# A change to a kernel

A Trainium2 kernel in raw Bass. Each change is traced through the code before it is run; then its result is given, and at the end why.

## The inputs

From the reference program:

~~~python
kernel_name = 'mk_cond_resid_d1_seqx_r4_586c96'
~~~

The reference program's inputs, by name, type and shape:

~~~text
x: float32 [128, 64, 1024]
cond_512: float32 [128, 128]
L0_cond_weights: float32 [4, 64, 64, 3]
L0_cond_biases: float32 [4, 64]
L0_cond_mod_w: float32 [4, 64, 128]
L0_cond_mod_b: float32 [4, 64]
~~~

## The kernel

This version passes the check below. Parts that the changes do not touch are left out, as marked.

~~~python
from contextlib import ExitStack
import concourse.bass as bass
from concourse import mybir
ALU = mybir.AluOpType
ACT = mybir.ActivationFunctionType
F32 = mybir.dt.float32
F32R = mybir.dt.float32r
B = 128
C = 64
NG = 4
NGR = B // NG
NC = NG * C
Q = 2
NQ = B // Q
L2 = 512
HW = L2 // 2 + 2
XW = 3 * HW
FFA = (1, 2, 3)
PW = (2 * HW + XW, 2 * XW)
CHUNKS = [(0, 43), (43, 43), (86, 42)]
EC = 43
XR = 3
XH = 2
TR = 3
NP = 4
ND = 2
P2, P3 = 3, 2
EPS = 1e-8 * (C * 9)
WARM3 = 22
PROLOGUE = [(0, u) for u in range(7)] + [(1, 0), (1, 1)]
SLOTS = [[(2, 0), (2, 1)], [(1, 4), (1, 5), (1, 6)], [(2, 2)], [(2, 3)]]
FIRST = {0: [[(1, 2), (1, 3)], [(2, 0), (2, 1)], [(1, 4), (1, 5), (1, 6)], [(2, 2)]],
         1: [[(1, 3), (2, 0), (2, 1)]] + SLOTS[1:]}
def shared(b):
    return b % NG in FFA
def n_shared(b):
    return sum(shared(i) for i in range(b))
def n_plain(b):
    return b - n_shared(b)
def units_of(b):
    g, i = divmod(b, NG)
    return [(g + d, u) for d, u in FIRST.get(g, SLOTS)[i] if g + d < NGR]
def weights_at(b):
    return next((g for g, u in units_of(b) if u == 6), 0) if b >= 0 else 0
ORDER = PROLOGUE + [x for b in range(B) for x in units_of(b)]
PLACE = {x: n for n, x in enumerate(ORDER)}
def build(nc, xin, xe, cw, a2, b1, q3, ed, wt, mwt, bb, st, eye, out, oe):
    with ExitStack() as ctx:
        def sb(name, shape, dt=F32):
            return ctx.enter_context(nc.sbuf_tensor(name, shape, dt))
        def sem(name):
            return ctx.enter_context(nc.semaphore(name))
        X = sb("X", [128, XR, Q * XW])
        xh = sb("xh", [128, XH, Q * XW], F32R)
        xl = sb("xl", [128, XH, Q * XW], F32R)
        M = sb("M", [128, 2, 256])
        T = sb("T", [128, TR, Q, L2])
        Wf = sb("Wf", [128, 2, 5, 128])
        W = sb("W", [128, 2, 5, 2, 2, 2, 128], F32R)
        Vf = sb("Vf", [128, 2, 3, 128])
        V = sb("V", [128, 2, 2, 2, 2, 2, 128], F32R)
        Vx = sb("Vx", [128, 2, 2, 128], F32R)
        Gf = sb("Gf", [128, 2, 4, 128])
        Gh = sb("Gh", [128, 2, 4, 128], F32R)
        Gl = sb("Gl", [128, 2, 3, 128], F32R)
        Q2f = sb("Q2f", [128, 2, 3, 128])
        Q2h = sb("Q2h", [128, 2, 3, 128], F32R)
        Q2l = sb("Q2l", [128, 2, 2, 128], F32R)
        Q3f = sb("Q3f", [128, 2, 2, 128])
        Q3h = sb("Q3h", [128, 2, 2, 128], F32R)
        Q3l = sb("Q3l", [128, 2, 128], F32R)
        ID = sb("ID", [128, 2, 128])
        A2h = sb("A2h", [128, 512], F32R)
        A2l = sb("A2l", [128, 512], F32R)
        B1h = sb("B1h", [128, 6, 2, C], F32R)
        B1l = sb("B1l", [128, 6, 2, C], F32R)
        B1dh = sb("B1dh", [128, 3, 2, C], F32R)
        B1dl = sb("B1dl", [128, 3, 2, C], F32R)
        Ch = sb("Ch", [128, 4, 128], F32R)
        Cl = sb("Cl", [128, 4, 128], F32R)
        q3s = sb("q3s", [128, 2, C])
        E = sb("E", [128, 4, 3, 128])
        BB = sb("BB", [128, 2, 4])
        EYE = sb("EYE", [128, 256])
        S = sb("S", [128, 4, B])
        AA = sb("AA", [128, 4, B])
        DD = sb("DD", [128, 4, B])
        RR = sb("RR", [128, 4, B])
        tmp = sb("tmp", [128, 4, B])
        kt = sb("kt", [128, B])
        D10 = sb("D10", [128, B])
        D10c = sb("D10c", [128, B])
        D21 = sb("D21", [128, B])
        D32 = sb("D32", [128, B])
        inv3 = sb("inv3", [128, B])
        b0z = sb("b0z", [128, B])
        cv = sb("cv", [128, B])
        one = sb("one", [128, 1])
        A2f = sb("A2f", [128, 512])
        Cf = sb("Cf", [128, 4, 128])
        XE = sb("XE", [128, B, 8])
        EP = sb("EP", [128, B, 3])
        ZE = sb("ZE", [128, EC, 7])
        Y = sb("Y", [128, EC, 12])
        U = sb("U", [128, EC, 10])
        HH = sb("HH", [128, EC, 10])
        b1t = sb("b1t", [128, 4, C])
        XS = sb("XS", [128, EC, 8])
        XB = sb("XB", [128, EC, 7])
        r32 = lambda ap: ap.bitcast(F32)
        Tw = T[0:64].rearrange("p s q k -> p (s q k)")
        WT = Tw[:, 0:768].rearrange("p (l t m) -> p l t m", l=4, t=3)
        SQ = Tw[:, 768:2304].rearrange("p (l t m) -> p l t m", l=4, t=3)
        flat = lambda t, a, e: t[:].rearrange("p a b -> p (a b)")[:, a:e]
        flat3 = lambda t, a, e: t[:].rearrange("p a v b -> p (a v b)")[:, a:e]
        MW = flat3(Gf, 0, 512).rearrange("p (l m) -> p l m", l=4)
        ST = flat3(Gf, 512, 512 + B)
        EK = [EYE[:]] + [flat3(Wf, 256 * k, 256 * k + 256) for k in range(3)]
        WARM = xl[:, 1, 0:640]
        Y1 = flat(AA, 0, 11 * EC).rearrange("p (b n) -> p b n", n=11)
        Y2 = flat(RR, 0, 10 * EC).rearrange("p (b n) -> p b n", n=10)
        def psum(name):
            return ctx.enter_context(nc.psum_tensor(name, [128, 512], F32))
        po = [psum("po0"), psum("po1")]
        pg = [psum(f"pg{i}") for i in range(NP)]
        pe_ = psum("pe")
        pm = psum("pm")
        ps = pm
        pb = [po[0][:, 0:320].rearrange("p (i o) -> p i o", o=C), po[1][:, 0:384].rearrange("p (i o) -> p i o", o=C)]
        s_in = {n: sem("i_" + n) for n in ("mwt", "st", "bb", "wt", "q3", "a2", "cw", "b1", "ed", "xe", "eye", "mw2", "wt2")}
        s_x = [sem(f"x{i}") for i in range(XR)]
        s_st = [sem(f"st{i}") for i in range(TR)]
        s_w = [sem("w0"), sem("w1")]
        s_ab, s_xh, s_xl, s_mm, s_m = sem("ab"), sem("xh"), sem("xl"), sem("mm"), sem("m")
        s_vf, s_vh, s_vl, s_v = sem("vf"), sem("vh"), sem("vl"), [sem("v0"), sem("v1")]
        s_o, s_td, s_tf, s_oe = sem("o"), sem("td"), sem("tf"), sem("oe")
        s_c, s_ce = sem("c"), sem("ce")
        s_q3f, s_q3h, s_q3l = sem("q3f"), sem("q3h"), sem("q3l")
        s_q2h, s_q2l, s_gh, s_gl, s_wh, s_wl = (sem(n) for n in ("q2h", "q2l", "gh", "gl", "wh", "wl"))
        s_id = sem("id")
        s_e, s_ed = sem("e"), sem("ed")
        s_a2, s_cl, s_b1d = sem("a2l"), sem("cl"), sem("b1d")
        s_pp, s_ch, s_one, s_ms, s_sq, s_ss, s_sc, s_k0, s_b1, s_ek, s_bp, s_dm, s_wb = (
            sem(n) for n in ("pp", "ch", "one", "ms", "sq", "ss", "sc", "k0", "b1", "ek", "bp", "dm", "wb"))
        SC_S, SC_SQ2, SC_A2, SC_S1, SC_D32, SC_A, SC_K1, SC_D, SC_K2, SC_K3, SC_CV = range(1, 12)
        K_A2, K_C, K_B1, K_B1D = 1, 2, 3, 4
        def bc(ap, n):
            return ap.unsqueeze(2).to_broadcast([ap.shape[0], ap.shape[1], n])
        def bc2(ap, n):
            return ap.rearrange("p (a b) -> p a b", a=2).unsqueeze(2).to_broadcast([ap.shape[0], 2, n * C, 2])
        def split_mm(eng, o, wh_, wl_, rh, rl, first, last):
            eng.matmul(o, wh_, rh, start=first, stop=False)
            eng.matmul(o, wh_, rl, start=False, stop=False)
            return eng.matmul(o, wl_, rh, start=False, stop=last)
        def lone_mm(eng, o, wh_, wl_, r, first, last):
            eng.matmul(o, wh_, r, start=first, stop=False)
            return eng.matmul(o, wl_, r, start=False, stop=last)
        def lone_low(eng, h, f):
            return eng.tensor_tensor(h, f, r32(h), ALU.subtract)
        def xs(t, i, k):
            if k == 0:
                return t[:, i, 0:4 * HW].rearrange("p (q w) -> p q w", q=Q)
            return t[:, i, :].rearrange("p (q w) -> p q w", q=Q)
        def x_at(b):
            return (0, 2 * HW, 0, XW)[b % NG]
        gs = lambda ap, g: ap[:, g * NG:(g + 1) * NG]
        bank = lambda ap, v: ap[:, 0:256 * v].rearrange("p (a v m) -> p a v m", a=2, v=v)
        cols = lambda ap: ap.rearrange("p a (m b) -> p a m b", b=2) if len(ap.shape) == 3 else ap.rearrange(
            "p a v (m b) -> p a (v m) b", b=2)
        cnt = lambda g, u: PLACE[g, u] + 1
        q3b = lambda: q3s[:].rearrange("p v o -> p (v o)").unsqueeze(2).to_broadcast([128, 2 * C, 2])
        q3d = lambda g, a: D32[:, g * NG + 2 * a:g * NG + 2 * a + 2].unsqueeze(1).to_broadcast([128, 2 * C, 2])
        edge_at = {}
        for j in range(4 * len(CHUNKS)):
# ... lines 175 to 178 left out
        def _(sp):
            mw = mwt.rearrange("p (l m) -> p l m", l=4)
            w3 = wt.rearrange("p (l t m) -> p l t m", l=4, t=3)
            for n, dst, src in (("mw2", MW[:, 2:4], mw[:, 2:4]),
# ... lines 183 to 189 left out
                                ("cw", Cf[:], cw.rearrange("p (d m) -> p d m", d=4))):
                sp.dma_start(dst, src).then_inc(s_in[n], 16)
            def load(n):
                if n >= XR:
                    sp.wait_ge(s_xl, n - XR + 1)
                sp.dma_start(xs(X, n % XR, n % 2)[:, :, 0:2 * HW], xin[n * Q:(n + 1) * Q].rearrange("b p k -> p b k")
                             ).then_inc(s_x[n % XR], 16)
            def store(n):
                sp.wait_ge(s_tf, n_shared(Q * n + Q))
                if n % 2 == 0:
                    sp.wait_ge(s_td, n_plain(Q * n + Q))
                sp.dma_start(out[n * Q:(n + 1) * Q].rearrange("b p k -> p b k"), T[:, n % TR]
                             ).then_inc(s_st[n % TR], 16)
            def cross(g, part):
                w = r32(W[:, g % 2])
                a, e = (0, 2) if part == 0 else (2, 5)
                f = min(e, 4)
                sp.wait_ge(s_wh, 2 * g + part + 1)
                sp.wait_ge(s_wl, 2 * g + part + 1)
                sp.dma_start(w[hi, a:e, :, :, 1], w[lo, a:e, :, :, 0]).then_inc(s_w[g % 2], 16)
                sp.dma_start(w[lo, a + 1:f + 1, :, :, 1], w[hi, a:f, :, :, 0]).then_inc(s_w[g % 2], 16)
            def cross_pair(a):
                w = r32(W[:, 0]).rearrange("p v t a r m -> p (v t) a r m")
                s = s_wb if a else s_w[0]
                for part, (i, e, f) in enumerate(((0, 4, 4), (4, 10, 8))):
                    sp.wait_ge(s_wh, part + 1)
                    sp.wait_ge(s_wl, part + 1)
                    sp.dma_start(w[hi, i:e, a, 1], w[lo, i:e, a, 0]).then_inc(s, 16)
                    sp.dma_start(w[lo, i + 2:f + 2, a, 1], w[hi, i:f, a, 0]).then_inc(s, 16)
            def cross_sums(g):
                w, v = r32(W[:, g % 2]), r32(V[:, g % 2])
                sp.wait_ge(s_vh, 2 * g + 2)
                sp.wait_ge(s_vl, 2 * g + 2)
                sp.dma_start(v[hi, :, :, :, 1], v[lo, :, :, :, 0]).then_inc(s_v[g % 2], 16)
                sp.dma_start(v[lo, 0, :, :, 1], w[hi, 0, :, :, 0]).then_inc(s_v[g % 2], 16)
                sp.dma_start(v[lo, 1, :, :, 1], r32(Vx[hi])).then_inc(s_v[g % 2], 16)
            load(0)
            load(1)
            sp.dma_start(E[:], ed.rearrange("p (l t m) -> p l t m", l=4, t=3)).then_inc(s_in["ed"], 16)
            load(2)
            sp.dma_start(XE[:], xe).then_inc(s_in["xe"], 16)
            cross_pair(0)
            cross_pair(1)
            cross_sums(0)
            load(XR)
            for g in range(NGR):
                n = NG // Q * g
                if n:
                    store(n - 1)
                if n + 1 + XR < NQ:
                    load(n + 1 + XR)
                if g + 1 < NGR:
                    cross(g + 1, 0)
                    cross(g + 1, 1)
                store(n)
                if g + 1 < NGR:
                    cross_sums(g + 1)
                if n + 2 + XR < NQ:
                    load(n + 2 + XR)
                if g == NGR - 2:
                    sp.wait_ge(s_ed, 5 * len(CHUNKS))
                    sp.dma_start(oe, EP[:]).then_inc(s_oe, 16)
# ... lines 252 to 256 left out
        def _(pe):
            def conv(b):
                g, i = divmod(b, NG)
                n, q = divmod(b, Q)
                if i == 0:
# ... lines 262 to 266 left out
                if q == 0:
                    pe.wait_ge(s_xh, n + 1)
                    pe.wait_ge(s_xl, n + 1)
                def part(o, blocks, x):
                    for j, v in enumerate(blocks):
                        w = [(W[:, g % 2, v, t, i // 2] if v < 5 else V[:, g % 2, v - 5, t, i // 2]
                              ).rearrange("p r (o b) -> p (r o) b", b=2)[:, :, i % 2] for t in range(2)]
                        at = x_at(b) + x + j
                        m = split_mm(pe, o, w[0], w[1], *[t[:, n % XH, at:at + o.shape[1]] for t in (xh, xl)],
                                     j == 0, j == len(blocks) - 1)
                    return m
                def result_free():
                    if b >= 2:
                        if shared(b - 2):
                            pe.wait_ge(s_tf, n_shared(b - 1))
                        else:
                            pe.wait_ge(s_td, n_plain(b - 1))
                if not shared(b):
                    result_free()
                    part(po[b % 2][:, :], (0, 1, 2, 3, 4), 0).then_inc(s_o, 1)
                    return
                k = n_shared(b)
# ... lines 289 to 291 left out
                if k:
                    pe.wait_ge(s_m, k)
                part(pm[:, 0:256], (5, 6, 4), HW).then_inc(s_mm, 1)
                result_free()
                part(po[b % 2][:, 0:256], (0, 2, 4), 0)
                part(po[b % 2][:, 256:512], (1, 3), 2 * HW).then_inc(s_o, 1)
            def unit(g, u):
                n = PLACE[g, u]
                o = [bank(pg[n % NP], 1)[:, :, 0]] if u in (1, 6) else [bank(pg[n % NP], 2)[:, :, v] for v in range(2)]
                if n >= NP:
                    pe.wait_ge(s_ce, n - NP + 1)
                def a_(o, p, d, first, last):
                    w = [t[:, 256 * p + 128 * d:256 * p + 128 * d + 128] for t in (A2h, A2l)]
                    if p == 0:
                        return split_mm(pe, o, *w, Q3h[:, :, 0], Q3l[:], first, last)
                    return lone_mm(pe, o, *w, Q3h[:, :, 1], first, last)
                def b_(o, v, p, first, last):
                    if p < 2:
                        w = [t[:, 2 * v - p + 1].rearrange("p r i -> p (r i)") for t in (B1h, B1l)]
                        return split_mm(pe, o, *w, Q2h[:, :, p], Q2l[:, :, p], first, last)
                    w = [t[:, v - 1].rearrange("p r i -> p (r i)") for t in (B1dh, B1dl)]
                    return lone_mm(pe, o, *w, Q2h[:, :, 2], first, last)
                def c_(o, v, p, first, last):
                    d = v - p
                    if p < 3:
                        return split_mm(pe, o, Ch[:, d, :], Cl[:, d, :], Gh[:, :, p], Gl[:, :, p], first, last)
                    return lone_mm(pe, o, Ch[:, 2 + d, :], Cl[:, 2 + d, :], Gh[:, :, 3], first, last)
# ... lines 319 to 374 left out
            def warm(n, at):
                for _ in range(n):
                    pe.matmul(at[:, :], WARM[:, 0:128], WARM[:, 128:640], start=True, stop=True)
            def scales(l):
                return pe.matmul(ps[:, l * 128:l * 128 + 128], MW[:, l, :], ST, start=True, stop=True)
            def energy(l):
                at = (0, 1, P2, P3)[l]
                o = pe_[:, 0:128] if l == 2 else ps[:, at * 128:at * 128 + 128]
                for t in range(3):
                    m = pe.matmul(o, SQ[:, l, t], tmp[0:64, at, :], start=t == 0, stop=t == 2)
                return m
            def static_sums(d):
# ... lines 387 to 389 left out
                def add(c, i, n, rhs, first, last=False):
                    return pe.matmul(pb[d][:, i:i + n], EK[c][p, at], rhs, start=first, stop=last)
                end = x[:, 2:3].to_broadcast([64, 2, C]) if d else x[:, 2:3]
                end3 = x[:, 3:4].to_broadcast([64, 2, C]) if d else x[:, 3:4]
                n = 2 if d else 1
                add(0, 0, 2, x[:, 0:3:2], True)
                add(2, 2, 2, x[:, 0:3:2], False)
                add(0, 4, n, end, False)
                add(0, 3, 1, x[:, 0:1], False)
                add(2, 1, 2, x[:, 0:3:2], False)
                add(1, 1, 2, x[:, 1:4:2], False)
                add(3, 2, 2, x[:, 1:4:2], False)
                add(1, 3, 1, x[:, 1:2], False)
                return add(1, 4, n, end3, False, True)
            pe.wait_ge(s_dm, 1)
            warm(7, pg[3])
            pe.wait_ge(s_in["mw2"], 16)
            pe.wait_ge(s_in["st"], 16)
            scales(P2)
            scales(P3).then_inc(s_pp, 1)
            warm(3, pg[3])
            pe.wait_ge(s_sq, 1)
            pe.wait_ge(s_sc, SC_SQ2)
            energy(2).then_inc(s_pp, 1)
            pe.wait_ge(s_in["mwt"], 16)
            scales(0)
            scales(1).then_inc(s_pp, 1)
            pe.wait_ge(s_in["b1"], 16)
            pe.wait_ge(s_ek, 3)
            static_sums(0).then_inc(s_bp, 1)
            pe.wait_ge(s_sq, 2)
            pe.wait_ge(s_ss, 2)
            for l in (0, 1, 3):
                m = energy(l)
            m.then_inc(s_pp, 1)
            pe.wait_ge(s_a2, 1)
            for x in PROLOGUE[:2]:
                unit(*x)
            static_sums(1).then_inc(s_bp, 1)
            pe.wait_ge(s_b1, 1)
            for x in PROLOGUE[2:4]:
                unit(*x)
            pe.wait_ge(s_in["ed"], 16)
            pe.wait_ge(s_sc, SC_K1)
            for t in range(3):
                m = pe.matmul(pe_[0:64, 0:128], E[0:64, 1, t, 0:64], tmp[0:64, 0, :], start=t == 0, stop=t == 2)
            m.then_inc(s_pp, 1)
            warm(5, po[1])
            pe.wait_ge(s_cl, 1)
            def constant(l, k, at):
                pe.wait_ge(s_sc, at)
                for t in range(3):
                    m = pe.matmul(pe_[0:64, 0:128], WT[:, l, t], tmp[0:64, k, :], start=t == 0, stop=t == 2)
                m.then_inc(s_pp, 1)
            for x in PROLOGUE[4:7]:
                unit(*x)
            constant(2, 1, SC_K2)
            for x in PROLOGUE[7:]:
                unit(*x)
            constant(3, 3, SC_K3)
            warm(WARM3, po[1])
            conv(0)
            for b in range(B):
                for x in units_of(b):
                    unit(*x)
                if b and divmod(b - 1, NG) in edge_at:
                    edge(*edge_at[divmod(b - 1, NG)])
                if b:
                    conv(b)
        @block.scalar
        def _(act):
            for n, dst, src in (("st", ST, st), ("wt2", WT[:, 2], wt.rearrange("p (l t m) -> p l t m", l=4, t=3)[:, 2]),
                                ("eye", EYE[:], eye)):
                act.dma_start(dst, src).then_inc(s_in[n], 16)
            def x_high(n):
                act.wait_ge(s_ab, 2 * n + 2)
                if n >= XH:
                    act.wait_ge(s_o, Q * (n - XH + 1))
                w = PW[n % 2]
                act.copy(xh[:, n % XH, 0:w], X[:, n % XR, 0:w]).then_inc(s_xh, 1)
            def m_out(b):
                k = n_shared(b)
                act.wait_ge(s_mm, k + 1)
                if k >= 2:
                    act.wait_ge(s_tf, k - 1)
                act.activation(M[:, k % 2, :], pm[:, 0:256], ACT.Identity,
                               bias=cv[:, b:b + 1], scale=DD[:, P3, b:b + 1]).then_inc(s_m, 1)
            def sums_high(g):
                act.wait_ge(s_vf, g + 1)
                if g >= 2:
                    act.wait_ge(s_o, NG * (g - 1))
                act.copy(V[:, g % 2, :, 0, :, 0], Vf[:, :, 0:3:2].rearrange("p a s m -> p s a m")).then_inc(s_vh, 1)
                if g:
                    act.wait_ge(s_v[(g - 1) % 2], 16 * 3 * ((g - 1) // 2 + 1))
                act.copy(Vx[:, 0], Vf[:, :, 1]).then_inc(s_vh, 1)
            def t_out(b):
                n = b // Q
                act.wait_ge(s_o, b + 1)
                if n >= TR:
                    act.wait_ge(s_st[n % TR], 16 * (n // TR))
                act.activation(T[:, n % TR, b % Q], po[b % 2][:, :], ACT.Identity,
                               bias=cv[:, b:b + 1], scale=DD[:, P3, b:b + 1]).then_inc(s_td, 1)
            def q3_full(g):
                act.wait_ge(s_q3l, 2 * g)
                for a in range(2):
                    for i in range(2):
                        b = g * NG + 2 * a + i
                        m = act.activation(Q3f[:, a].rearrange("p v (o b) -> p (v o) b", b=2)[:, :, i],
                                           q3s[:].rearrange("p v o -> p (v o)"), ACT.Copy, scale=D32[:, b:b + 1])
                m.then_inc(s_q3f, 1)
            def q3_high(g):
                act.wait_ge(s_q3f, g + 1)
                if g:
                    act.wait_ge(s_c, cnt(g - 1, 1))
                act.copy(Q3h[:], Q3f[:]).then_inc(s_q3h, 1)
            def high(g, u):
                act.wait_ge(s_ce, cnt(g, u))
                if u < 2:
                    v = slice(0, 2) if u == 0 else slice(2, 3)
                    if g:
                        act.wait_ge(s_c, cnt(g - 1, 3))
                    act.copy(Q2h[:, :, v], Q2f[:, :, v]).then_inc(s_q2h, 1)
                elif u < 4:
                    v = slice(0, 2) if u == 2 else slice(2, 4)
                    if g:
                        act.wait_ge(s_c, cnt(g - 1, 6))
                    act.copy(Gh[:, :, v], Gf[:, :, v]).then_inc(s_gh, 1)
                else:
                    v = slice(0, 2) if u == 4 else slice(2, 5)
                    if g >= 2:
                        act.wait_ge(s_o, NG * (g - 1))
                    act.copy(W[:, g % 2, v, 0, :, 0].rearrange("p v a m -> p a v m"), Wf[:, :, v]).then_inc(s_wh, 1)
            act.wait_ge(s_one, 1)
            act.activation(one[:], one[:], ACT.Abs_reciprocal_sqrt)
            act.wait_ge(s_in["wt2"], 16)
            twice = lambda l: WT[:, l].unsqueeze(2).to_broadcast([64, 3, 2, C])
            pairs = lambda l: SQ[:, l].rearrange("p t (d m) -> p t d m", d=2)
            act.activation(pairs(2), twice(2), ACT.Square).then_inc(s_sq, 1)
            act.wait_ge(s_in["a2"], 16)
            act.copy(A2h[:], A2f[:]).then_inc(s_k0, 1)
            act.wait_ge(s_sc, SC_A2)
            act.activation(RR[:, P2, :], AA[:, P2, :], ACT.Abs_reciprocal_sqrt).then_inc(s_ss, 1)
            act.wait_ge(s_in["wt"], 32)
            for l in (0, 1):
                act.activation(pairs(l), twice(l), ACT.Square)
            act.activation(pairs(3), twice(3), ACT.Square).then_inc(s_sq, 1)
            act.wait_ge(s_sc, SC_S1)
            act.activation(tmp[:, 0:3], S[:, 0:3], ACT.Square).then_inc(s_ss, 1)
            act.wait_ge(s_in["cw"], 16)
            act.copy(Ch[:], Cf[:]).then_inc(s_k0, 1)
            q3_high(0)
            act.wait_ge(s_bp, 1)
            act.wait_ge(s_ms, 1)
            act.copy(B1h[:, 1:6, 0, :], pb[0])
            act.copy(B1h[:, 0:5, 1, :], pb[0]).then_inc(s_k0, 1)
            act.wait_ge(s_sc, SC_A)
            act.activation(RR[:, 0:3, :], AA[:, 0:3, :], ACT.Abs_reciprocal_sqrt).then_inc(s_ss, 1)
            high(0, 0)
            high(0, 1)
            act.wait_ge(s_bp, 2)
            act.copy(B1dh[:], pb[1].rearrange("p (i h) o -> p i h o", h=2)).then_inc(s_k0, 1)
            x_high(0)
            high(0, 2)
            high(0, 3)
            q3_high(1)
            high(0, 4)
            high(0, 6)
            sums_high(0)
            high(1, 0)
            high(1, 1)
            q3_high(2)
            for b in range(B):
                g, i = divmod(b, NG)
                if i == 0:
                    if b == 0:
                        x_high(1)
                    if b:
                        x_high(2 * g + 1)
                    for x in units_of(b):
                        high(*x)
                    if g + 3 < NGR and b:
                        q3_full(g + 3)
                        q3_high(g + 3)
                elif i == 1:
                    if b == 1:
                        act.wait_ge(s_sc, SC_CV)
                    t_out(b - 1)
                    for x in units_of(b):
                        if x[1] < 5:
                            high(*x)
                    m_out(b)
                    for x in units_of(b):
                        if x[1] == 6:
                            high(*x)
                    if b == 1:
                        q3_full(3)
                        q3_high(3)
                    if g + 1 < NGR and g:
                        x_high(2 * g + 2)
                elif i == 2:
                    if b == 2:
                        for x in units_of(b):
                            if x[1] != 5:
                                high(*x)
                    m_out(b)
                    if b == 2:
                        x_high(2)
                    if weights_at(b - 1):
                        sums_high(weights_at(b - 1))
                    if b > 2:
                        for x in units_of(b):
                            high(*x)
                else:
                    if b == 3:
                        sums_high(1)
                    for x in units_of(b):
                        high(*x)
                    m_out(b)
        @block.gpsimd
        def _(pool):
            pool.memset(r32(WARM), 1.0).then_inc(s_dm, 1)
            pool.memset(one[:], 1.0).then_inc(s_one, 1)
            for t in (B1h, B1l):
                pool.memset(r32(t[:, 0, 0, :]), 0.0)
                m = pool.memset(r32(t[:, 5, 1, :]), 0.0)
            m.then_inc(s_ms, 1)
            for d in range(2):
                pool.memset(r32(W[lo, d, 0, :, :, 1]), 0.0)
            for t in (ZE, Y, U, HH):
                m = pool.memset(t[:], 0.0)
            m.then_inc(s_ms, 1)
            pool.wait_ge(s_ms, 2)
            def x_parts(n):
                pool.wait_ge(s_x[n % XR], 16 * (n // XR + 1))
                x = xs(X, n % XR, 1) if n % 2 else X[:, n % XR, 2 * HW:2 * HW + XW].unsqueeze(1)
                pool.tensor_tensor(x[:, :, 2 * HW:3 * HW], x[:, :, 1:HW + 1], x[:, :, HW:2 * HW], ALU.subtract
                                   ).then_inc(s_ab, 1)
                pool.wait_ge(s_ab, 2 * n + 1)
                pool.tensor_tensor(x[:, :, 0:HW], x[:, :, 0:HW], x[:, :, HW:2 * HW], ALU.subtract).then_inc(s_ab, 1)
            def q3_full(g):
                if g:
                    pool.wait_ge(s_q3h, g)
                    pool.wait_ge(s_q3l, 2 * g)
                for a in range(2):
                    m = pool.tensor_tensor(Q3f[:, a].rearrange("p v (o b) -> p (v o) b", b=2), q3b(), q3d(g, a), ALU.mult)
                m.then_inc(s_q3f, 1)
            def q3_low(g):
                pool.wait_ge(s_q3h, g + 1)
                pool.tensor_tensor(Q3l[:], Q3f[:, :, 0], r32(Q3h[:, :, 0]), ALU.subtract).then_inc(s_q3l, 1)
                pool.wait_ge(s_q3l, 2 * g + 1)
                lone_low(pool, Q3h[hi, :, 1], Q3f[hi, :, 1]).then_inc(s_q3l, 1)
                pool.wait_ge(s_q3l, 2 * g + 2)
            def low(g, u):
                if u == 0:
                    pool.wait_ge(s_q2h, 2 * g + 1)
                    pool.tensor_tensor(Q2l[:], Q2f[:, :, 0:2], r32(Q2h[:, :, 0:2]), ALU.subtract).then_inc(s_q2l, 1)
                elif u == 1:
                    pool.wait_ge(s_q2h, 2 * g + 2)
                    pool.wait_ge(s_q2l, 2 * g + 1)
                    lone_low(pool, Q2h[hi, :, 2], Q2f[hi, :, 2]).then_inc(s_q2l, 1)
                    pool.wait_ge(s_q2l, 2 * g + 2)
                elif u == 2:
                    pool.wait_ge(s_gh, 2 * g + 1)
                    pool.tensor_tensor(Gl[:, :, 0:2], Gf[:, :, 0:2], r32(Gh[:, :, 0:2]), ALU.subtract).then_inc(s_gl, 1)
                elif u == 3:
                    pool.wait_ge(s_gh, 2 * g + 2)
                    pool.tensor_tensor(Gl[:, :, 2], Gf[:, :, 2], r32(Gh[:, :, 2]), ALU.subtract).then_inc(s_gl, 1)
                    pool.wait_ge(s_gl, 3 * g + 2)
                    lone_low(pool, Gh[hi, :, 3], Gf[hi, :, 3]).then_inc(s_gl, 1)
                    pool.wait_ge(s_gl, 3 * g + 3)
            def identity(g):
                if g:
                    pool.wait_ge(s_ce, cnt(g - 1, 5))
                pool.tensor_tensor(cols(ID[:]), EYE[:, 0:C].unsqueeze(1).unsqueeze(3).to_broadcast([128, 2, C, 2]),
                                   bc2(gs(inv3, g), 1), ALU.mult).then_inc(s_id, 1)
            pool.wait_ge(s_k0, K_C)
            pool.wait_ge(s_b1, 1)
            pool.tensor_tensor(Cl[:], Cf[:], r32(Ch[:]), ALU.subtract).then_inc(s_cl, 1)
            x_parts(0)
            pool.wait_ge(s_sc, SC_D)
            pool.wait_ge(s_in["eye"], 16)
            identity(0)
            q3_full(1)
            q3_low(1)
            q3_full(2)
            q3_low(2)
            pool.wait_ge(s_wl, 2)
            x_parts(1)
            for b in range(B):
                g, i = divmod(b, NG)
                if i == 0:
                    if b:
                        for x in units_of(b):
                            low(*x)
                    if g + 1 < NGR:
                        identity(g + 1)
                elif i == 1:
                    if b == 1:
                        for x in units_of(b):
                            low(*x)
                    if g + 1 < NGR:
                        x_parts(2 * g + 2)
                    if g + 3 < NGR:
                        q3_low(g + 3)
                    if g + 1 < NGR:
                        x_parts(2 * g + 3)
                elif i == 2:
                    for x in units_of(b):
                        if x[1] < 4:
                            low(*x)
                else:
                    for x in units_of(b):
                        low(*x)
        @block.vector
        def _(dve):
            chain = [0]
            def link(ins):
                chain[0] += 1
                ins.then_inc(s_ch, 1)
                dve.wait_ge(s_ch, chain[0])
            def reached(ins):
                ins.then_inc(s_sc, 1)
            tt = dve.tensor_tensor
            bias = lambda l: BB[:, 0, l:l + 1]
            def x_low(n):
                dve.wait_ge(s_xh, n + 1)
                w = PW[n % 2]
                tt(xl[:, n % XH, 0:w], X[:, n % XR, 0:w], r32(xh[:, n % XH, 0:w]), ALU.subtract).then_inc(s_xl, 1)
            def t_out(b):
                n, q = divmod(b, Q)
                k = n_shared(b)
                dve.wait_ge(s_m, k + 1)
                dve.wait_ge(s_o, b + 1)
                if n >= TR:
                    dve.wait_ge(s_st[n % TR], 16 * (n // TR))
                dve.scalar_tensor_tensor(out=T[:, n % TR, q].rearrange("p (e k) -> p e k", e=2),
                                         in0=po[b % 2][:, :].rearrange("p (e k) -> p e k", e=2),
                                         scalar=DD[:, P3, b:b + 1],
                                         in1=M[:, k % 2, :].unsqueeze(1).to_broadcast([128, 2, 256]),
                                         op0=ALU.mult, op1=ALU.add).then_inc(s_tf, 1)
            def full(g, u):
                n = PLACE[g, u]
                dve.wait_ge(s_c, n + 1)
                src = pg[n % NP]
                if u < 2:
                    if g:
                        dve.wait_ge(s_q2h, 2 * g - 1 + u)
                        dve.wait_ge(s_q2l, 2 * g - 1 + u)
                    if u == 0:
                        m = tt(cols(Q2f[:, :, 0:2]), cols(bank(src, 2)), bc2(gs(D21, g), 2), ALU.mult)
                    else:
                        m = tt(cols(Q2f[:, :, 2]), cols(bank(src, 1)), bc2(gs(D21, g), 1), ALU.mult)
                elif u < 4:
                    if g:
                        dve.wait_ge(s_gh, 2 * g - 3 + u)
                        dve.wait_ge(s_gl, 3 * g - 2 if u == 2 else 3 * g)
                    m = tt(cols(Gf[:, :, 2 * u - 4:2 * u - 2]), cols(bank(src, 2)), bc2(gs(D10c, g), 2), ALU.mult)
                elif u < 6:
                    if g:
                        dve.wait_ge(s_wh, 2 * g - 5 + u)
                    m = tt(cols(Wf[:, :, 2 * u - 8:2 * u - 6]), cols(bank(src, 2)), bc2(gs(S[:, 0], g), 2), ALU.mult)
                    if u == 5:
                        link(m)
                        dve.wait_ge(s_id, g + 1)
                        m = tt(Wf[lo, :, 2], Wf[lo, :, 2], ID[lo], ALU.add)
                else:
                    m = tt(cols(Wf[:, :, 4]), cols(bank(src, 1)), bc2(gs(S[:, 0], g), 1), ALU.mult)
                m.then_inc(s_ce, 1)
            def q2_low(g):
                dve.wait_ge(s_q2h, 2 * g + 1)
                tt(Q2l[:], Q2f[:, :, 0:2], r32(Q2h[:, :, 0:2]), ALU.subtract).then_inc(s_q2l, 1)
                dve.wait_ge(s_q2h, 2 * g + 2)
                lone_low(dve, Q2h[hi, :, 2], Q2f[hi, :, 2]).then_inc(s_q2l, 1)
            def g_low(g):
                dve.wait_ge(s_gh, 2 * g + 1)
                tt(Gl[:, :, 0:2], Gf[:, :, 0:2], r32(Gh[:, :, 0:2]), ALU.subtract).then_inc(s_gl, 1)
                dve.wait_ge(s_gh, 2 * g + 2)
                tt(Gl[:, :, 2], Gf[:, :, 2], r32(Gh[:, :, 2]), ALU.subtract).then_inc(s_gl, 1)
                lone_low(dve, Gh[hi, :, 3], Gf[hi, :, 3]).then_inc(s_gl, 1)
            def w_low(g, part):
                v = slice(0, 2) if part == 0 else slice(2, 5)
                dve.wait_ge(s_wh, 2 * g + part + 1)
                w = [W[:, g % 2, v, t, :, 0].rearrange("p v a m -> p a v m") for t in range(2)]
                tt(w[1], Wf[:, :, v], r32(w[0]), ALU.subtract).then_inc(s_wl, 1)
            def sums(g):
                dve.wait_ge(s_ce, cnt(g, 5))
                if g:
                    dve.wait_ge(s_vh, 2 * g)
                tt(Vf[:], Wf[:, :, 0:3], Wf[:, :, 1:4], ALU.add).then_inc(s_vf, 1)
            def sums_low(g):
                dve.wait_ge(s_vh, 2 * g + 1)
                tt(V[:, g % 2, :, 1, :, 0], Vf[:, :, 0:3:2].rearrange("p a s m -> p s a m"), r32(V[:, g % 2, :, 0, :, 0]),
                   ALU.subtract).then_inc(s_vl, 1)
                dve.wait_ge(s_vh, 2 * g + 2)
                tt(Vx[hi, 1], Vf[hi, :, 1], r32(Vx[hi, 0]), ALU.subtract).then_inc(s_vl, 1)
            def edge_in(c):
                a, n = CHUNKS[c]
                cs = slice(a, a + n)
                tt(XS[:, 0:n], XE[:, cs, :], bc(S[:, 0, cs], 8), ALU.mult).then_inc(s_ed, 1)
            def edge(c, k, part):
                a, n = CHUNKS[c]
                cs = slice(a, a + n)
                got = lambda f, w: pe_[:, f * n:(f + w) * n].rearrange("p (b n) -> p b n", n=w)
                y1, y2 = Y1[:, 0:n], Y2[:, 0:n]
                if part == 0:
                    dve.wait_ge(s_e, 4 * c + k + 1)
                    if k == 0:
# ... lines 797 to 806 left out
                    else:
                        v = y1[:, :, 0:3]
                        link(tt(v, got(0, 3), bc(DD[:, P3, cs], 3), ALU.mult))
                        dve.scalar_tensor_tensor(out=EP[:, cs], in0=v, scalar=bias(3), in1=XE[:, cs, 1:4],
                                                 op0=ALU.add, op1=ALU.add).then_inc(s_ed, 1)
                elif part == 1:
                    if k == 1:
                        link(tt(y1[:, :, 0:11], Y[:, 0:n, 1:12], Y[:, 0:n, 0:11], ALU.add))
# ... lines 815 to 828 left out
            def final():
                dve.wait_ge(s_pp, 7)
                link(tt(cv[lo], pe_[0:64, 0:128], DD[lo, P3, :], ALU.mult))
                link(dve.tensor_scalar(cv[lo], cv[lo], BB[lo, 0, 3:4], None, ALU.add))
                reached(dve.tensor_copy(cv[hi], cv[lo]))
            def edges_begin():
                link(tt(b0z[:], AA[:, 0], DD[:, 0], ALU.mult))
                tt(D10[:], DD[:, 0], DD[:, 1], ALU.mult)
                link(dve.tensor_scalar(b0z[:], b0z[:], bias(0), None, ALU.mult))
                dve.wait_ge(s_in["xe"], 16)
                dve.wait_ge(s_ms, 2)
                edge_in(0)
            def newton(l, t, also=None):
                link(tt(t, RR[:, l], AA[:, l], ALU.mult))
                if also:
                    tt(kt[:], RR[:, l], also[0], ALU.mult)
                link(dve.scalar_tensor_tensor(out=t, in0=t, scalar=-0.5, in1=RR[:, l], op0=ALU.mult, op1=ALU.mult))
                if also:
                    reached(dve.scalar_tensor_tensor(out=also[1], in0=t, scalar=1.5, in1=kt[:], op0=ALU.add, op1=ALU.mult))
                return dve.scalar_tensor_tensor(out=DD[:, l], in0=t, scalar=1.5, in1=RR[:, l], op0=ALU.add, op1=ALU.mult)
            psv = ps[:, :].rearrange("p (l b) -> p l b", l=4)
            dve.wait_ge(s_in["bb"], 16)
            dve.wait_ge(s_pp, 1)
            reached(tt(S[:, 2:4], psv[:, 2:4], bc(BB[:, 1, 2:4], B), ALU.add))
            dve.wait_ge(s_sc, SC_S)
            reached(tt(tmp[:, P2], S[:, P2], S[:, P2], ALU.mult))
            dve.wait_ge(s_in["eye"], 16)
            for k, c in enumerate((6.0, 15.0, 20.0)):
                dve.tensor_scalar(EK[k + 1], EYE[:], c, None, ALU.mult).then_inc(s_ek, 1)
            dve.wait_ge(s_pp, 2)
            reached(dve.tensor_scalar(AA[:, P2], pe_[:, 0:128], EPS, None, ALU.add))
            dve.wait_ge(s_pp, 3)
            reached(tt(S[:, 0:2], psv[:, 0:2], bc(BB[:, 1, 0:2], B), ALU.add))
            dve.wait_ge(s_sc, SC_S1)
            dve.wait_ge(s_ss, 1)
            link(newton(P2, tmp[:, P2], (S[:, P3], D32[:])))
            dve.wait_ge(s_sc, SC_D32)
            dve.wait_ge(s_in["q3"], 16)
            for a in range(2):
                m = tt(Q3f[:, a].rearrange("p v (o b) -> p (v o) b", b=2), q3b(), q3d(0, a), ALU.mult)
# ... lines 869 to 883 left out
            dve.wait_ge(s_k0, K_B1D)
            dve.wait_ge(s_sc, SC_A)
            dve.wait_ge(s_ss, 3)
            dve.wait_ge(s_k0, K_B1D)
# ... lines 888 to 890 left out
            reached(dve.scalar_tensor_tensor(out=D10c[:], in0=DD[:, 0], scalar=1.0 / 32.0, in1=DD[:, 1],
                                             op0=ALU.mult, op1=ALU.mult))
            reached(tt(inv3[:], AA[:, P3], DD[:, P3], ALU.mult))
            dve.wait_ge(s_sc, SC_K1)
            full(0, 2)
            full(0, 3)
# ... lines 897 to 917 left out
            for b in range(B):
                g, i = divmod(b, NG)
                if b == 4:
                    edges_begin()
                if b and shared(b - 1):
                    t_out(b - 1)
                if weights_at(b - 1):
                    sums(weights_at(b - 1))
                for x in units_of(b):
                    full(*x)
                    if x[1] == 6:
                        w_low(x[0], 0)
                        w_low(x[0], 1)
                if b == 0:
                    g_low(1)
                if weights_at(b - 1):
                    sums_low(weights_at(b - 1))
                if i == 2 and g + 1 < NGR:
                    x_low(2 * g + 2)
                if b == 1:
                    x_low(1)
                elif i == 0 and b:
                    x_low(2 * g + 1)
                for part, back in ((0, 1), (1, 2), (2, 6)):
                    if divmod(b - back, NG) in edge_at:
                        edge(*edge_at[divmod(b - back, NG)], part)
            t_out(B - 1)
def layouts(x, cond_512, w, bia, mw, mb):
    import numpy as np
    f = np.float32
    B, C, L = x.shape
# ... lines 949 to 986 left out
    out = dict(xin=xin, xe=xe, cw=cw.reshape(128, 512), a2=a2.reshape(128, 512), b1=b1.reshape(128, 4 * 64),
               q3=q3.reshape(128, 128), ed=ed.reshape(128, 12 * 128), wt=wt.reshape(64, 12 * 64),
               mwt=mwt.reshape(128, 512), bb=bb.reshape(128, 8), st=cond_512.T, eye=np.concatenate([np.eye(128, dtype=f), np.tile(np.eye(128, C, dtype=f), 2)], axis=1))
    return {k: np.ascontiguousarray(v) for k, v in out.items()}
_ORDER = ["xin", "xe", "cw", "a2", "b1", "q3", "ed", "wt", "mwt", "bb", "st", "eye"]
def kernel(x, cond_512, L0_cond_weights, L0_cond_biases, L0_cond_mod_w, L0_cond_mod_b):
# ... lines 993 to 999 left out
    args = [nc.dram_tensor(f"in_{n}", d[n].shape, F32, kind="ExternalInput").ap() for n in _ORDER]
    out = nc.dram_tensor("out_0", (B, 128, L2), F32, kind="ExternalOutput").ap()
    oe = nc.dram_tensor("out_1", (128, B, 3), F32, kind="ExternalOutput").ap()
# ... lines 1003 to 1012 left out
~~~

## The check

Each version is built for the chip and then run in the instruction-level simulator with its race detector on. The run must end, and the outputs must be finite and agree with the reference within bounds. A version can fail by a data race, a semaphore race, a deadlock, NaN or inf, wrong values, a read of memory that it has not written, or a refusal by the build. The simulator fills memory that was never written with NaN and refuses most reads of bytes that still belong to an earlier tile.

## Change 1, to the kernel above

~~~diff
--- before.py
+++ after.py
@@ -30,7 +30,9 @@
 PROLOGUE = [(0, u) for u in range(7)] + [(1, 0), (1, 1)]
 SLOTS = [[(2, 0), (2, 1)], [(1, 4), (1, 5), (1, 6)], [(2, 2)], [(2, 3)]]
 FIRST = {0: [[(1, 2), (1, 3)], [(2, 0), (2, 1)], [(1, 4), (1, 5), (1, 6)], [(2, 2)]],
-         1: [[(1, 3), (2, 0), (2, 1)]] + SLOTS[1:]}
+         1: [[(1, 3), (2, 0), (2, 1)]] + SLOTS[1:],
+         NGR - 3: [[(2, 0), (2, 1)], [(1, 4), (1, 5), (1, 6)], [(2, 2), (2, 3)], []],
+         NGR - 2: [[(1, 4), (1, 5), (1, 6)], [], [], []]}
 def shared(b):
     return b % NG in FFA
 def n_shared(b):
@@ -497,6 +499,13 @@
                         m = act.activation(Q3f[:, a].rearrange("p v (o b) -> p (v o) b", b=2)[:, :, i],
                                            q3s[:].rearrange("p v o -> p (v o)"), ACT.Copy, scale=D32[:, b:b + 1])
                 m.then_inc(s_q3f, 1)
+            def identity(g):
+                if g:
+                    act.wait_ge(s_ce, cnt(g - 1, 5))
+                for b in range(NG):
+                    m = act.activation(cols(ID[:])[:, b // 2, :, b % 2], EYE[:, 0:C], ACT.Copy,
+                                       scale=inv3[:, g * NG + b:g * NG + b + 1])
+                m.then_inc(s_id, 1)
             def q3_high(g):
                 act.wait_ge(s_q3f, g + 1)
                 if g:
@@ -551,6 +560,8 @@
             x_high(0)
             high(0, 2)
             high(0, 3)
+            act.wait_ge(s_sc, SC_D)
+            identity(0)
             q3_high(1)
             high(0, 4)
             high(0, 6)
@@ -558,52 +569,46 @@
             high(1, 0)
             high(1, 1)
             q3_high(2)
+            def highs(b, part):
+                for x in units_of(b):
+                    if x[1] in part:
+                        high(*x)
+            def sums_behind(b):
+                if weights_at(b - 1):
+                    sums_high(weights_at(b - 1))
             for b in range(B):
                 g, i = divmod(b, NG)
                 if i == 0:
-                    if b == 0:
-                        x_high(1)
-                    if b:
-                        x_high(2 * g + 1)
-                    for x in units_of(b):
-                        high(*x)
+                    x_high(2 * g + 1)
+                    highs(b, (0, 1, 2, 3, 4, 6))
                     if g + 3 < NGR and b:
                         q3_full(g + 3)
                         q3_high(g + 3)
+                    if g + 1 < NGR:
+                        identity(g + 1)
                 elif i == 1:
                     if b == 1:
                         act.wait_ge(s_sc, SC_CV)
                     t_out(b - 1)
-                    for x in units_of(b):
-                        if x[1] < 5:
-                            high(*x)
+                    highs(b, (0, 1, 4))
                     m_out(b)
-                    for x in units_of(b):
-                        if x[1] == 6:
-                            high(*x)
+                    highs(b, (6,))
+                    sums_behind(b)
                     if b == 1:
                         q3_full(3)
                         q3_high(3)
                     if g + 1 < NGR and g:
                         x_high(2 * g + 2)
                 elif i == 2:
-                    if b == 2:
-                        for x in units_of(b):
-                            if x[1] != 5:
-                                high(*x)
+                    highs(b, (4, 6))
                     m_out(b)
                     if b == 2:
                         x_high(2)
-                    if weights_at(b - 1):
-                        sums_high(weights_at(b - 1))
-                    if b > 2:
-                        for x in units_of(b):
-                            high(*x)
+                    sums_behind(b)
+                    highs(b, (2, 3))
                 else:
-                    if b == 3:
-                        sums_high(1)
-                    for x in units_of(b):
-                        high(*x)
+                    sums_behind(b)
+                    highs(b, (2, 3))
                     m_out(b)
         @block.gpsimd
         def _(pool):
@@ -657,18 +662,11 @@
                     pool.wait_ge(s_gl, 3 * g + 2)
                     lone_low(pool, Gh[hi, :, 3], Gf[hi, :, 3]).then_inc(s_gl, 1)
                     pool.wait_ge(s_gl, 3 * g + 3)
-            def identity(g):
-                if g:
-                    pool.wait_ge(s_ce, cnt(g - 1, 5))
-                pool.tensor_tensor(cols(ID[:]), EYE[:, 0:C].unsqueeze(1).unsqueeze(3).to_broadcast([128, 2, C, 2]),
-                                   bc2(gs(inv3, g), 1), ALU.mult).then_inc(s_id, 1)
             pool.wait_ge(s_k0, K_C)
             pool.wait_ge(s_b1, 1)
             pool.tensor_tensor(Cl[:], Cf[:], r32(Ch[:]), ALU.subtract).then_inc(s_cl, 1)
             x_parts(0)
             pool.wait_ge(s_sc, SC_D)
-            pool.wait_ge(s_in["eye"], 16)
-            identity(0)
             q3_full(1)
             q3_low(1)
             q3_full(2)
@@ -680,9 +678,8 @@
                 if i == 0:
                     if b:
                         for x in units_of(b):
-                            low(*x)
-                    if g + 1 < NGR:
-                        identity(g + 1)
+                            if x[1] < 4:
+                                low(*x)
                 elif i == 1:
                     if b == 1:
                         for x in units_of(b):
~~~

### Trace

1. Hunks, in order.
 - FIRST gains keys NGR-3 = 29 and NGR-2 = 30. It alters `units_of`, `weights_at` and so the tail of PE, ACT and DVE.
 - ACT gains `identity(g)`. It waits s_ce, writes ID, reads EYE and inv3, and increments s_id.
 - The ACT prologue gains `act.wait_ge(s_sc, SC_D)` and `identity(0)` before `q3_high(1)`.
 - The ACT main loop is rewritten with `highs` and `sums_behind`, with `identity(g + 1)` last in i == 0.
 - Pool loses its `identity`, the wait on s_in["eye"], and both calls.
 - Pool's i == 0 filters units to u < 4.

2. The tables. B = 128, NG = 4, NGR = 32.
 - g = 29: b=116 has (31,0),(31,1). b=117 has (30,4),(30,5),(30,6). b=118 has (31,2),(31,3). b=119 has nothing.
 - g = 30: b=120 has (31,4),(31,5),(31,6). The remaining slots are empty.
 - g = 31: SLOTS gives g+1 = 32 and g+2 = 33, both filtered.
 - Each unit of group 31 still appears exactly once, so PLACE has no gap. The old table had (31,4..6) at b=121, so these now fall in an i == 0 slot.

3. Is the operand form of ACT `identity` legal and equal to the old one? `cols(ID[:])` is [128, 2, 64, 2]; index `[:, b // 2, :, b % 2]` gives [128, 64] with step 2. The input `EYE[:, 0:C]` is [128, 64] and the scale is a [128, 1] column of inv3 at g*4+b. The old form paired a, b with column 2a+b, the same value. Everything is SBUF fp32, and the Trainium skill's ScalarE page gives the instruction a per-partition scale operand. The values agree.

4. Who orders the EYE bytes now that `pool.wait_ge(s_in["eye"], 16)` is gone? DVE executes `dve.wait_ge(s_in["eye"], 16)` before the EK loop, and only later issues `reached(tt(inv3[:], ...))`. ACT waits `SC_D` = 8. Printed increments: S, SQ2, A2, S1, D32 are 1 to 5; A is among left-out lines; D10c then inv3 come just before DVE's own SC_K1 wait, which fits 7 and 8. DVE's eye wait thus precedes the eighth increment. EYE and inv3 are both ordered before `identity(0)`.

5. ID reuse: `identity(g)` waits `s_ce >= cnt(g-1, 5)`, the increment on the add that reads ID. Only ACT increments s_id now, once per call on its fourth activation, behind three others in the same FIFO. The write-after-read closes by that wait.

6. Prologue: can `identity(0)` block? It stands after `high(0, 3)` and needs only SC_D, which DVE raises before `full(0, 2)`. `full(0, 5)` needs s_id 1, and no ACT work before `identity(0)` waits on unit 5 or 6. `high(0, 6)` comes after it. No cycle here.

7. Main loop, first trips on ACT.
 - b=0: `x_high(1)`, high(1,2), high(1,3), then `identity(1)` waiting cnt(0,5), a prologue unit. s_id reaches 2.
 - b=1: (2,0),(2,1) pass through part (0,1,4).
 - b=2: (1,4) and (1,6) run before `m_out(2)`; DVE's `full(1,5)` needs s_id 2, present since b=0.
 - b=3: `sums_behind(3)` sees `weights_at(2)` = 1, so sums_high(1), then high(2,2), then m_out(3). This matches the old order.
 - b=4: high(2,3), high(3,0), high(3,1), q3 for group 4, `identity(2)` waiting cnt(1,5) from b=2. s_id reaches 3.

8. Middle trip, g = 10. b=40 carries (12,0),(12,1) and then `identity(11)`. b=41 carries (11,4..6), where `full(11,5)` waits s_id 12. Calls identity(0)..identity(11) number 12, the last of them at b=40. It holds because unit 5 of g+1 sits one slot after the identity call.

9. Pool filter: `low` has branches only for u = 0 to 3, so skipping 4 and above does nothing. b=118 reaches low(31,2), low(31,3) through the i == 2 filter. Nothing is lost.

10. Tail at b=116 to b=119. b=116: `identity(30)` waits cnt(29,5), long met; s_id becomes 31. b=117: `full(30,5)` waits s_id 31, met. b=118: m_out, sums_high(30), then highs for (31,2),(31,3). At b=121 `sums_behind` would find `weights_at(120)` = 31, so that placement is covered.

11. W reuse at b=120: high(31,4) waits `s_o >= NG * (g - 1)` = 120, which is conv(119). PE issues conv(119) before unit(31,4), so that wait can be met. The interior waits of unit are partly left out; nothing here rests on them.

12. Tail at b=120 on ACT: does `identity(31)` arrive in time? The order is `x_high(61)`, then `highs(b, (0, 1, 2, 3, 4, 6))`, which calls high(31,4) and high(31,6), and only afterwards `identity(g + 1)` = identity(31).
 - high(31,6) begins `act.wait_ge(s_ce, cnt(31, 6))`.
 - DVE at b=120 runs full(31,4), full(31,5), full(31,6) in turn. s_ce is incremented once per full, so cnt(31,6) needs full(31,6).
 - full(31,5) does `link(m)` and then `dve.wait_ge(s_id, g + 1)` = 32.
 - s_id increments so far: identity(0), and identity(1)..identity(30) from b = 0..116. That is 31.
 - The 32nd is identity(31), queued on ACT behind high(31,6).

 ACT waits for DVE and DVE waits for ACT. Both waits sit in in-order streams, and no other engine increments s_id after the Pool version's removal.

13. Could any other increment fill s_ce to cnt(31,6)? (31,6) is the last entry of ORDER, so its count is the total number of fulls. With full(31,5) and full(31,6) unfinished, s_ce stays two short. There is no escape.

14. Weighing: values, legality and buffer ordering close in steps 3 to 5. The cycle of step 12 holds on every schedule, and no earlier fault was found. The forecast is that execution stops at b=120, with ACT on s_ce and DVE on s_id.

Verdict before the run: it deadlocks (chance of passing: 2 in 100).

### Result

The version deadlocked.

~~~text
DeadlockException: Deadlock detected!
simulate(): machine quiescent with 10 timeline(s) still parked — deadlock:
  Core 0: DVE waits for ACT, ACT waits for DVE.
  Core 0: DVE is stuck at I-10910 (TensorTensor, kernel.py:751): id (Sem146) is 31 and must be >= 32. ACT I-8177 (Activation, kernel.py:506) would add 1, but comes 5 instructions after I-8171, where ACT is stuck.
  Core 0: ACT is stuck at I-8171 (EventSemaphore, just before kernel.py:530): ce (Sem136) is 222 and must be >= 224. DVE I-10910 (TensorTensor, kernel.py:751) would add 1, but DVE is stuck at it; 1 more instruction would add to it.
  Core 0: SP is stuck at I-751 (DMACopy, kernel.py:211): wl (Sem145) is 62 and must be >= 63. DVE I-10914 (TensorTensor, kernel.py:770) would add 1, but comes 2 instructions after I-10910, where DVE is stuck; 1 more instruction would add to it.
  Core 0: PE is stuck at I-6333 (EventSemaphore, just before kernel.py:154): xl (Sem123) is 61 and must be >= 62. DVE I-10918 (TensorTensor, kernel.py:714) would add 1, but comes 4 instructions after I-10910, where DVE is stuck; 2 more instructions would add to it.
  Core 0: PL is stuck at I-10968 (EventSemaphore, just after kernel.py:633): ba
~~~

## Trying a fix

Step 12 found it: DVE needs `id` 32, which only `identity(31)` raises, while ACT is stuck at `ce` 222 of 224 in `high(31, 6)`. The repair must put `identity(g + 1)` ahead of that slot's unit 6; its own `s_ce` wait, `cnt(30, 5)`, is met since b=117.

~~~diff
--- before.py
+++ after.py
@@ -581,10 +581,10 @@
                 if i == 0:
                     x_high(2 * g + 1)
+                    if g + 1 < NGR:
+                        identity(g + 1)
                     highs(b, (0, 1, 2, 3, 4, 6))
                     if g + 3 < NGR and b:
                         q3_full(g + 3)
                         q3_high(g + 3)
-                    if g + 1 < NGR:
-                        identity(g + 1)
                 elif i == 1:
                     if b == 1:
~~~

At b=120 `identity(31)` now precedes `high(31, 6)`, so `full(31, 5)` gets `s_id` 32. The `s_ce` wait in the moved call is always for unit 5 of group g, finished in an earlier slot or, at b=0, before the prologue's `high(0, 6)`. The count of calls stays 32 and the reuse of ID stays guarded. The remaining risk is a fault in the tail after b=120, such as `sums_high(31)` or left-out waits of `unit`; the printed waits show none. Chance of passing: 91 in 100.

The patched version passed the check.

The run confirms that the cycle is gone and that the tail after b=120 completes; the patched version was not run on a chip. The patch cures the fault and keeps ACT `identity` and the new FIRST entries. In each i == 0 slot with `g + 1 < NGR`, the high copies now queue behind four activations. Placing the call between units 4 and 6 would also break the cycle.

## Why change 1 failed

The rule comes from the code: each engine passes its waits in stream order, so an increment queued behind a wait cannot serve what that wait depends on. Before the change Pool issued `identity(g + 1)`, and its `low` has no wait for units 4 to 6. The old table also put group 31's unit 5 at b = 121, one slot later. A chip would hang too: the Trainium skill's page on debugging hangs lists unsatisfiable semaphore waits as a cause (not run).

The trace in hindsight. The forecast of the trace was right. Step 12 decided it, and step 13 closed the escape. Step 4 rested partly on left-out lines when it placed the sixth s_sc increment, and said so; step 11 set the left-out waits of `unit` aside. The patched version keeps the ACT `identity`, the removed Pool wait on s_in["eye"] and the new tail table, so its pass agrees with steps 3 to 6 as far as the simulator goes.

To carry over. When a producer moves to another engine's stream, or a table shifts work to another slot, check at every trip, the last ones included, that no wait ahead of the producer's increment depends on the consumer of that increment.
